# A change to a kernel

A Trainium2 kernel in Tile for eight cores. Each change is traced through the code before it is run; then its result is given, and at the end why.

## The inputs

From the reference program:

~~~python
kernel_name = 'mk_adaln_d1_jaxref_r4_ba4b26'
~~~

The reference program's inputs, by name, type and shape, before any split over the cores:

~~~text
L0_attn_inputs: bfloat16 [8, 1024, 256]
L0_attn_w_in: bfloat16 [768, 256]
L0_attn_w_out: bfloat16 [256, 256]
L0_attn_b_out: bfloat16 [256]
L0_ffn_W_r: bfloat16 [256, 256]
L0_ffn_W_k: bfloat16 [256, 256]
L0_ffn_W_v: bfloat16 [256, 256]
L0_ffn_mu_r: bfloat16 [256]
L0_ffn_mu_k: bfloat16 [256]
L0_c: bfloat16 [8, 256]
L0_wmod: bfloat16 [256, 1536]
~~~

## The kernel

This version passes the check below.

~~~python
import concourse.bass as bass
import concourse.tile as tile
from concourse import mybir
from concourse.libnrt import ArmIdentity, get_dma_mask_from_physical, logical_to_physical_core_id
BF = mybir.dt.bfloat16
F32 = mybir.dt.float32
ALU = mybir.AluOpType
ACT = mybir.ActivationFunctionType
AX = ("core_a", "core_b", "hbm")
NB = 8
H, HD = 16, 16
EPS = 1e-5
def input_shard_spec():
    return {"L0_attn_inputs": (AX, None, None), "L0_c": (AX, None)}
def _target(arm):
    base = arm.logical - arm.logical % 8
    phys = logical_to_physical_core_id(base)
    return phys, ArmIdentity(phys, n=128).pa
def kernel(tc, ins, outs):
    nc = tc.nc
    x_d, w_in_d, w_out_d, b_out_d = (ins[k] for k in ("L0_attn_inputs", "L0_attn_w_in", "L0_attn_w_out", "L0_attn_b_out"))
    wr_d, wk_d, wv_d = ins["L0_ffn_W_r"], ins["L0_ffn_W_k"], ins["L0_ffn_W_v"]
    mur_d, muk_d, c_d, wmod_d = ins["L0_ffn_mu_r"], ins["L0_ffn_mu_k"], ins["L0_c"], ins["L0_wmod"]
    out_d = outs[0]
    RING = 2
    LAG = 4
    import contextlib
    with contextlib.ExitStack() as st:
        cst = st.enter_context(tc.sbuf_pool(name="cst", bufs=1))
        wk = st.enter_context(tc.sbuf_pool(name="wk", bufs=8))
        pp = st.enter_context(tc.sbuf_pool(name="pp", bufs=LAG + 3))
        ps_s = st.enter_context(tc.psum_pool(name="ps_s", bufs=RING))
        ps_a = st.enter_context(tc.psum_pool(name="ps_a", bufs=1))
        ps_m = st.enter_context(tc.psum_pool(name="ps_m", bufs=7 - 2 * RING))
        st.enter_context(tc.manual_schedule())
        xs = cst.tile([128, NB, 256], BF, name="xs")
        xv = x_d[0, :, :].rearrange("(b p) d -> p b d", p=128)
        win = cst.tile([128, 6, 256], BF, name="win")
        wiv = w_in_d[:, :].rearrange("(k p) d -> p k d", p=128)
        wmod = cst.tile([128, 2, 1536], BF, name="wmod")
        wmv = wmod_d[:, :].rearrange("(k p) e -> p k e", p=128)
        ccol = cst.tile([128, 2], BF, name="ccol")
        bcol = cst.tile([128, 2], BF, name="bcol")
        mur = cst.tile([128, 2], BF, name="mur")
        muk = cst.tile([128, 2], BF, name="muk")
        wout = cst.tile([128, 2, 256], BF, name="wout")
        wr = cst.tile([128, 2, 256], BF, name="wr")
        wkk = cst.tile([128, 2, 256], BF, name="wkk")
        wv = cst.tile([128, 2, 256], BF, name="wv")
        nc.sync.dma_start(out=xs[:, 0:2, :], in_=xv[:, 0:2, :])
        nc.scalar.dma_start(out=ccol[:], in_=c_d[0, :].rearrange("(k p) -> p k", p=128))
        nc.sync.dma_start(out=win[:, 0:4, :], in_=wiv[:, 0:4, :])
        nc.sync.dma_start(out=wmod[:, :, 0:512], in_=wmv[:, :, 0:512])
        nc.sync.dma_start(out=win[:, 4:6, :], in_=wiv[:, 4:6, :])
        nc.sync.dma_start(out=xs[:, 2:4, :], in_=xv[:, 2:4, :])
        nc.sync.dma_start(out=wmod[:, :, 512:1536], in_=wmv[:, :, 512:1536])
        for t, d in ((bcol, b_out_d), (mur, mur_d), (muk, muk_d)):
            nc.sync.dma_start(out=t[:], in_=d[:].rearrange("(k p) -> p k", p=128))
        for t, d in ((wout, w_out_d), (wr, wr_d), (wkk, wk_d), (wv, wv_d)):
            nc.sync.dma_start(out=t[:], in_=d[:, :].rearrange("(k p) d -> p k d", p=128))
        nc.sync.dma_start(out=xs[:, 4:8, :], in_=xv[:, 4:8, :])
        onesb = cst.tile([128, 512], BF, name="onesb")
        nc.vector.memset(onesb[:], 1.0)
        ident = cst.tile([128, 128], BF, name="ident")
        nc.gpsimd.affine_select(out=ident[:], in_=onesb[:, 0:128], compare_op=ALU.is_equal, fill=0.0, base=0,
                                pattern=[[-1, 128]], channel_multiplier=1)
        neghalf = cst.tile([128, 4], F32, name="neghalf")
        nc.gpsimd.memset(neghalf[:], -0.5)
        hm4 = cst.tile([128, 4, 2], F32, name="hm4")
        nc.gpsimd.memset(hm4[:], 0.25)
        nc.gpsimd.affine_select(out=hm4[:], in_=hm4[:], compare_op=ALU.is_ge, fill=0.0, base=0,
                                pattern=[[-16, 4], [-64, 2]], channel_multiplier=1)
        nc.gpsimd.affine_select(out=hm4[:], in_=hm4[:], compare_op=ALU.is_ge, fill=0.0, base=15,
                                pattern=[[16, 4], [64, 2]], channel_multiplier=-1)
        hm = cst.tile([128, 4], F32, name="hm")
        nc.vector.tensor_reduce(out=hm[:], in_=hm4[:], op=ALU.max, axis=mybir.AxisListType.X)
        KT = cst.tile([128, 2, 1024], BF, name="KT")
        QM = cst.tile([128, NB, 2, 4, 128], BF, name="QM")
        V = cst.tile([128, NB, H, HD + 1], BF, name="V")
        h2T = cst.tile([128, 2, 1026], BF, name="h2T")
        xb = cst.tile([128, NB, 256], BF, name="xb")
        y = cst.tile([128, NB, 256], BF, name="y")
        rec = cst.tile([128, NB, H], F32, name="rec")
        recv = cst.tile([128, 8, NB, 256], BF, name="recv")
        wu = ps_s.tile([128, 512], F32, name="wu", tag="S")
        for _ in range(6):
            nc.tensor.matmul(wu[:], lhsT=onesb[:, 0:128], rhs=onesb[:], start=True, stop=True)
        sil = cst.tile([128, 2, 2], BF, name="sil")
        def mod_cols(lo, hi):
            pm = ps_m.tile([128, hi - lo], F32, name="pmod", tag="m")
            for m in range(lo, hi):
                for k in range(2):
                    for s in range(2):
                        nc.tensor.matmul(pm[:, m - lo:m - lo + 1], lhsT=wmod[:, k, m * 128:(m + 1) * 128],
                                         rhs=sil[:, k, s:s + 1], start=(k + s == 0), stop=(k + s == 2))
            return pm
        modT = cst.tile([128, 12], F32, name="modT")
        winT = cst.tile([128, 2, 768], BF, name="winT")
        def ln_stats(src, name):
            st6 = wk.tile([128, 6], F32, name=name + "st", tag=name + "st")
            nc.vector.bn_stats(out=st6[:], in_=src)
            mv = wk.tile([128, 2], F32, name=name + "mv", tag=name + "mv")
            nc.vector.bn_aggr(out=mv[:], in_=st6[:])
            ve = wk.tile([128, 1], F32, name=name + "ve", tag=name + "ve")
            nc.vector.tensor_scalar(out=ve[:], in0=mv[:, 1:2], scalar1=EPS, scalar2=None, op0=ALU.add)
            rs = wk.tile([128, 1], F32, name=name + "rs", tag=name + "rs")
            nc.gpsimd.tensor_tensor(out=rs[:], in0=ve[:], in1=neghalf[:, 0:1], op=ALU.pow)
            return mv[:, 0:1], rs[:]
        mv1 = cst.tile([128, NB, 2], F32, name="mv1")
        ve1 = cst.tile([128, NB], F32, name="ve1")
        rs1 = cst.tile([128, NB], F32, name="rs1")
        def ln1_moments(i):
            st6 = wk.tile([128, 6], F32, name="l1st", tag="l1st")
            nc.vector.bn_stats(out=st6[:], in_=xs[:, i, :])
            nc.vector.bn_aggr(out=mv1[:, i, :], in_=st6[:])
        def ln1_rstd(lo, hi):
            nc.vector.tensor_scalar(out=ve1[:, lo:hi], in0=mv1[:, lo:hi, 1], scalar1=EPS, scalar2=None, op0=ALU.add)
            nc.gpsimd.tensor_tensor(out=rs1[:, lo:hi], in0=ve1[:, lo:hi], in1=neghalf[:, 0:hi - lo], op=ALU.pow)
        def ln_apply(src, mv, rs, name):
            xn = wk.tile([128, 256], BF, name=name + "xn", tag=name + "xn")
            nc.vector.tensor_scalar(out=xn[:], in0=src, scalar1=mv, scalar2=rs, op0=ALU.subtract, op1=ALU.mult)
            return xn
        def to_T(xn, dst, sc, bi, name, act=False):
            pt = ps_m.tile([128, 2, 128], BF, name=name, tag="m")
            for k in range(2):
                nc.tensor.transpose(pt[:, k, :], xn[:, k * 128:(k + 1) * 128], ident[:])
            for k in range(2):
                if act and k == 0:
                    nc.scalar.activation(out=dst(k), in_=pt[:, k, :], func=ACT.Identity, scale=sc[:, k:k + 1], bias=bi[:, k:k + 1])
                else:
                    nc.vector.tensor_scalar(out=dst(k), in0=pt[:, k, :], scalar1=sc[:, k:k + 1], scalar2=bi[:, k:k + 1],
                                            op0=ALU.mult, op1=ALU.add)
        def prep(i, early=False):
            xn = ln_apply(xs[:, i, :], mv1[:, i, 0:1], rs1[:, i:i + 1], "l1")
            yield
            hT = wk.tile([128, 2, 128], BF, name="hT", tag="hT")
            to_T(xn, lambda k: hT[:, k, :], modT[:, 2:4], modT[:, 0:2], "phT", act=early)
            yield
            pk = ps_m.tile([128, 2, 2, 128], F32, name="pqk", tag="m")
            for s in range(2):
                for g in range(2):
                    for k in range(2):
                        nc.tensor.matmul(pk[:, s, g, :], lhsT=winT[:, k, s * 256 + g * 128:s * 256 + (g + 1) * 128], rhs=hT[:, k, :],
                                         start=(k == 0), stop=(k == 1))
            qT = wk.tile([128, 2, 128], BF, name="qT", tag="qT")
            nc.vector.tensor_copy(out=qT[:], in_=pk[:, 0, :, :])
            if early:
                nc.scalar.activation(out=KT[:, :, i * 128:(i + 1) * 128], in_=pk[:, 1, :, :], func=ACT.Copy)
            else:
                nc.vector.tensor_copy(out=KT[:, :, i * 128:(i + 1) * 128], in_=pk[:, 1, :, :])
            for e in range(4):
                nc.vector.tensor_scalar(out=QM[:, i, :, e, :], in0=qT[:], scalar1=hm[:, e:e + 1], scalar2=None, op0=ALU.mult)
            yield
            pv = ps_m.tile([128, 256], F32, name="pv", tag="m")
            for k in range(2):
                nc.tensor.matmul(pv[:], lhsT=hT[:, k, :], rhs=winT[:, k, 512:768], start=(k == 0), stop=(k == 1))
            nc.vector.tensor_copy(out=V[:, i, :, 0:HD], in_=pv[:].rearrange("p (h d) -> p h d", h=H))
            yield
        def ln1_late():
            for i in range(4, NB):
                ln1_moments(i)
                if i % 2:
                    yield
            ln1_rstd(4, NB)
            yield
        W = {}
        gates = cst.tile([128, 4], F32, name="gates")
        mus = cst.tile([128, 8], F32, name="mus")
        bbc = cst.tile([128, 256], BF, name="bbc")
        def weights2():
            pm = mod_cols(4, 12)
            nc.vector.tensor_copy(out=modT[:, 4:12], in_=pm[:])
            yield
            nc.vector.tensor_scalar(out=modT[:, 8:10], in0=modT[:, 8:10], scalar1=1.0, scalar2=None, op0=ALU.add)
            sgs, abs_ = [], []
            for o, m, f in ((0, 4, 1.0), (2, 10, 0.5)):
                sg = cst.tile([128, 2], F32, name=f"sg{o}")
                nc.vector.tensor_scalar(out=sg[:], in0=modT[:, m:m + 2], scalar1=0.0, scalar2=2.0 * f, op0=ALU.is_ge, op1=ALU.mult)
                ab = cst.tile([128, 2], F32, name=f"ab{o}")
                nc.vector.tensor_scalar(out=ab[:], in0=modT[:, m:m + 2], scalar1=-1.0, scalar2=0.25, op0=ALU.mult, op1=ALU.max)
                sgs.append(sg), abs_.append(ab)
            for o, m, f in ((0, 4, 1.0), (2, 10, 0.5)):
                nc.vector.tensor_tensor(out=abs_[o // 2][:], in0=modT[:, m:m + 2], in1=abs_[o // 2][:], op=ALU.max)
            for o, m in ((0, mur), (4, muk)):
                nc.vector.tensor_copy(out=mus[:, o:o + 2], in_=m[:])
                nc.vector.tensor_scalar(out=mus[:, o + 2:o + 4], in0=m[:], scalar1=-1.0, scalar2=1.0, op0=ALU.mult, op1=ALU.add)
            for o, m, f in ((0, 4, 1.0), (2, 10, 0.5)):
                nc.vector.scalar_tensor_tensor(out=gates[:, o:o + 2], in0=sgs[o // 2][:], scalar=-f, in1=abs_[o // 2][:], op0=ALU.add, op1=ALU.mult)
            yield
            bg = cst.tile([128, 2], F32, name="bg")
            nc.vector.tensor_tensor(out=bg[:], in0=bcol[:], in1=gates[:, 0:2], op=ALU.mult)
            bls = []
            for k in range(2):
                bl = cst.tile([128, 128], BF, name=f"bl{k}")
                nc.vector.tensor_scalar(out=bl[:], in0=onesb[:, 0:128], scalar1=bg[:, k:k + 1], scalar2=None, op0=ALU.mult)
                bls.append(bl)
            yield
            pb = ps_m.tile([128, 256], F32, name="pb", tag="m")
            for k in range(2):
                nc.tensor.matmul(pb[:, k * 128:(k + 1) * 128], lhsT=bls[k][:], rhs=ident[:], start=True, stop=True)
            nc.vector.tensor_copy(out=bbc[:], in_=pb[:])
            yield
            def tr(src, name):
                pt = ps_m.tile([128, 2, 256], BF, name=name, tag="m")
                for k in range(2):
                    for e in range(2):
                        nc.tensor.transpose(pt[:, k, e * 128:(e + 1) * 128], src[:, e, k * 128:(k + 1) * 128], ident[:])
                return pt
            for src, o, name in ((wout, 0, "woT"), (wv, 2, "wvT")):
                g = cst.tile([128, 2, 256], BF, name=name + "g")
                for e in range(2):
                    nc.vector.tensor_scalar(out=g[:, e, :], in0=src[:, e, :], scalar1=gates[:, o + e:o + e + 1], scalar2=None, op0=ALU.mult)
                yield
                pt = tr(g, name + "p")
                t = cst.tile([128, 2, 256], BF, name=name)
                nc.vector.tensor_copy(out=t[:], in_=pt[:])
                W[name] = t
                yield
            for src, o, name in ((wkk, 4, "wkT"), (wr, 0, "wrT")):
                pt = tr(src, name + "p")
                W[name] = [cst.tile([128, 2, 256], BF, name=f"{name}{s}") for s in range(2)]
                for s in range(2):
                    for k in range(2):
                        nc.vector.tensor_scalar(out=W[name][s][:, k, :], in0=pt[:, k, :], scalar1=mus[:, o + 2 * s + k:o + 2 * s + k + 1], scalar2=None, op0=ALU.mult)
                yield
        A = {}
        def normalise(i, acc):
            nc.vector.reciprocal(out=rec[:, i, :], in_=acc[:, :, HD])
            A[i] = cst.tile([128, H, HD], BF, name=f"A{i}")
            nc.vector.tensor_tensor(out=A[i][:], in0=acc[:, :, 0:HD], in1=rec[:, i, :].unsqueeze(2).to_broadcast([128, H, HD]), op=ALU.mult)
        def post(i, tail=False):
            pt = ps_m.tile([128, 2, 128], BF, name="paT", tag="m")
            Af = A[i][:].rearrange("p h d -> p (h d)")
            for k in range(2):
                nc.tensor.transpose(pt[:, k, :], Af[:, k * 128:(k + 1) * 128], ident[:])
            aT = wk.tile([128, 2, 128], BF, name="aT", tag="aT")
            nc.vector.tensor_copy(out=aT[:], in_=pt[:])
            nc.gpsimd.tensor_tensor(out=xb[:, i, :], in0=xs[:, i, :], in1=bbc[:], op=ALU.add)
            yield
            po = ps_m.tile([128, 256], F32, name="po", tag="m")
            for k in range(2):
                nc.tensor.matmul(po[:], lhsT=aT[:, k, :], rhs=W["woT"][:, k, :], start=(k == 0), stop=(k == 1))
            x1 = wk.tile([128, 256], BF, name="x1", tag="x1")
            nc.vector.tensor_tensor(out=x1[:], in0=po[:], in1=xb[:, i, :], op=ALU.add)
            stats = ln_stats(x1[:], "l2")
            yield 3
            xn = ln_apply(x1[:], *stats, "l2")
            yield
            o = 2 + i * 128
            to_T(xn, lambda k: h2T[:, k, o:o + 128], modT[:, 8:10], modT[:, 6:8], "ph2T", act=tail)
            yield
            pk = ps_m.tile([128, 2, 128], F32, name="pfk", tag="m")
            for d in range(2):
                n = 0
                for s in range(2):
                    for k in range(2):
                        nc.tensor.matmul(pk[:, d, :], lhsT=W["wkT"][s][:, k, d * 128:(d + 1) * 128], rhs=h2T[:, k, o - s:o - s + 128], start=(n == 0), stop=(n == 3))
                        n += 1
            kr = wk.tile([128, 2, 128], BF, name="kr", tag="kr")
            nc.vector.tensor_scalar(out=kr[:], in0=pk[:], scalar1=0.0, scalar2=None, op0=ALU.max)
            k2 = wk.tile([128, 2, 128], BF, name="k2", tag="k2")
            nc.vector.tensor_tensor(out=k2[:], in0=kr[:], in1=kr[:], op=ALU.mult)
            yield
            pr = ps_m.tile([128, 256], F32, name="pfr", tag="m")
            n = 0
            for s in range(2):
                for k in range(2):
                    nc.tensor.matmul(pr[:], lhsT=h2T[:, k, o - s:o - s + 128], rhs=W["wrT"][s][:, k, :], start=(n == 0), stop=(n == 3))
                    n += 1
            t = wk.tile([128, 256], BF, name="t", tag="t")
            nc.scalar.activation(out=t[:], in_=pr[:], func=ACT.Tanh, scale=0.5)
            yield
            pv = ps_m.tile([128, 256], F32, name="pfv", tag="m")
            for d in range(2):
                nc.tensor.matmul(pv[:], lhsT=k2[:, d, :], rhs=W["wvT"][:, d, :], start=(d == 0), stop=(d == 1))
            u = wk.tile([128, 256], BF, name="u", tag="u")
            nc.vector.scalar_tensor_tensor(out=u[:], in0=t[:], scalar=1.0, in1=pv[:], op0=ALU.add, op1=ALU.mult)
            nc.vector.tensor_tensor(out=y[:, i, :], in0=x1[:], in1=u[:], op=ALU.add)
            yield
        ov = out_d[:, :, :].rearrange("r (b p) d -> p r b d", p=128)
        with tc.collective(replica_groups=[list(range(8))], shared_outs=[recv[:]], sems=NB) as cc:
            def send(i):
                for arm in tc.SwitchCoreId([mybir.EngineType.Pool, mybir.EngineType.SP], n=128):
                    phys, pa = _target(arm)
                    r = arm.logical % 8
                    if r:
                        cc.remote_dma(recv[:, r, i, :], y[:, i, :], remote_sem=cc.sems[i], pid=pa.pnc, routing_id=pa.rid,
                                      dma_engine_mask=get_dma_mask_from_physical(int(arm), phys))
                    else:
                        if i == 0:
                            cc.wait_entry_barrier(synchronizes=[recv[:]])
                        tot = 0
                        for q in range(int(arm) // 8 * 8, int(arm) // 8 * 8 + 8):
                            if q != int(arm):
                                tot += bin(get_dma_mask_from_physical(q, int(arm))).count("1")
                        cc.wait_inc(cc.sems[i], tot, acquire=[recv[:, 1:8, i, :]])
                        nc.sync.dma_start(out=ov[:, 0, i, :], in_=y[:, i, :])
                        nc.sync.dma_start(out=ov[:, 1:8, i, :], in_=recv[:, 1:8, i, :])
            units = [(i, j, g) for i in range(NB) for j in [i] + list(range(i)) for g in range(2)]
            N = len(units)
            first_of = {i: min(n for n, x in enumerate(units) if x[0] == i) for i in range(NB)}
            last_of = {i: max(n for n, x in enumerate(units) if x[0] == i) for i in range(NB)}
            acc = {}
            pend = {}
            def scores(n):
                i, j, g = units[n]
                S = ps_s.tile([128, 2, 4, 128], F32, name="S", tag="S")
                for t in range(2):
                    b = 64 * t
                    nc.tensor.matmul(S[:, t], lhsT=KT[b:b + 64, g, j * 128:(j + 1) * 128], rhs=QM[b:b + 64, i, g],
                                     start=True, stop=True, tile_position=(b, 0))
                P = pp.tile([128, 8, 128], BF, name="P", tag="P")
                nc.scalar.activation(out=P[:], in_=S[:].rearrange("p t e q -> p (t e) q"), func=ACT.Exp)
                if j == i:
                    nc.gpsimd.affine_select(out=P[:], in_=P[:], compare_op=ALU.is_ge, fill=0.0, base=0,
                                            pattern=[[0, 8], [1, 128]], channel_multiplier=-1)
                pend[n] = P
            def values(n):
                i, j, g = units[n]
                P = pend.pop(n)
                if n == first_of[i]:
                    acc[i] = ps_a.tile([128, H, HD + 1], F32, name="acc", tag="acc")
                for e in range(8):
                    h = g * 8 + e
                    nc.tensor.matmul(acc[i][:, h, :], lhsT=P[:, e, :], rhs=V[:, j, h, :],
                                     start=(n == first_of[i] and e == 0), stop=(n == last_of[i] and e == 7), skip_group_check=True)
                if n == last_of[i]:
                    normalise(i, acc.pop(i))
            ln1_moments(0)
            th = cst.tile([128, 2], F32, name="th")
            nc.scalar.activation(out=th[:], in_=ccol[:], func=ACT.Tanh, scale=0.5)
            ch = cst.tile([128, 2], F32, name="ch")
            nc.vector.tensor_scalar(out=ch[:], in0=ccol[:], scalar1=0.5, scalar2=None, op0=ALU.mult)
            silf = cst.tile([128, 2], F32, name="silf")
            nc.vector.scalar_tensor_tensor(out=silf[:], in0=th[:], scalar=1.0, in1=ch[:], op0=ALU.add, op1=ALU.mult)
            nc.vector.tensor_copy(out=sil[:, :, 0], in_=silf[:])
            nc.vector.tensor_tensor(out=sil[:, :, 1], in0=silf[:], in1=sil[:, :, 0], op=ALU.subtract)
            ln1_moments(1)
            ln1_rstd(0, 2)
            nc.gpsimd.memset(V[:, :, :, HD:HD + 1], 1.0)
            nc.gpsimd.memset(h2T[:, :, 0:2], 0.0)
            pT = ps_s.tile([128, 4, 256], BF, name="pwT", tag="S")
            for e in range(4):
                for k in range(2):
                    nc.tensor.transpose(pT[:, e, k * 128:(k + 1) * 128], win[:, e, k * 128:(k + 1) * 128], ident[:])
            nc.scalar.activation(out=winT[:, :, 0:256].rearrange("p k (e f) -> p e k f", e=2),
                                 in_=pT[:, 0:2, :].rearrange("p e (k f) -> p e k f", k=2), func=ACT.Copy)
            xns = prep(0, True), prep(1, True)
            for x in xns:
                next(x)
            nc.vector.tensor_copy(out=winT[:, :, 256:512].rearrange("p k (e f) -> p e k f", e=2),
                                  in_=pT[:, 2:4, :].rearrange("p e (k f) -> p e k f", k=2))
            pm = mod_cols(0, 4)
            nc.vector.tensor_copy(out=modT[:, 0:2], in_=pm[:, 0:2])
            nc.vector.tensor_scalar(out=modT[:, 2:4], in0=pm[:, 2:4], scalar1=1.0, scalar2=None, op0=ALU.add)
            next(xns[0])
            next(xns[1])
            next(xns[0])
            pT2 = ps_s.tile([128, 2, 256], BF, name="pwT2", tag="S")
            for e in range(2):
                for k in range(2):
                    nc.tensor.transpose(pT2[:, e, k * 128:(k + 1) * 128], win[:, 4 + e, k * 128:(k + 1) * 128], ident[:])
            nc.scalar.activation(out=winT[:, :, 512:768].rearrange("p k (e f) -> p e k f", e=2),
                                 in_=pT2[:].rearrange("p e (k f) -> p e k f", k=2), func=ACT.Copy)
            scores(0)
            scores(1)
            next(xns[1])
            ln1_moments(2)
            ln1_moments(3)
            ln1_rstd(2, 4)
            for x in xns:
                for _ in x:
                    pass
            class Side:
                def __init__(self, name, gen, at):
                    self.name, self.gen, self.at = name, gen, at
            side = []
            done = set()
            sends = []
            def advance(x, now, gap):
                try:
                    w = next(x.gen)
                    x.at = now + max(gap, w or 0) if gap > 1 else now + 1
                except StopIteration:
                    side.remove(x)
                    done.add(x.name)
                    if x.name[0] == "o":
                        sends.append((now + 3, int(x.name[1:])))
            def step(now, rate, gap=2):
                ran = 0
                for x in list(side):
                    if ran < rate and x.at <= now and (x.name[0] != "o" or "w" in done):
                        advance(x, now, gap)
                        ran += 1
            def flush_sends(now):
                for x in list(sends):
                    if x[0] <= now:
                        send(x[1])
                        sends.remove(x)
            done |= {"p0", "p1"}
            for name, gen, at in (("p2", prep(2), 2), ("p3", prep(3), 3), ("l", ln1_late(), 6), ("w", weights2(), 5),
                                  ("p4", prep(4), 12), ("p5", prep(5), 18), ("p6", prep(6), 28), ("p7", prep(7), 42)):
                side.append(Side(name, gen, at))
            n = 2
            while n < N + LAG:
                if n < N:
                    i = units[n][0]
                    while i and f"p{i}" not in done:
                        advance([x for x in side if x.name == f"p{i}"][0], n, 1)
                    scores(n)
                if n >= LAG:
                    m = n - LAG
                    values(m)
                    if m == last_of[units[m][0]]:
                        side.append(Side(f"o{units[m][0]}", post(units[m][0], units[m][0] == NB - 1), n + 1))
                step(n, 2, 1 if n < 8 or n > 58 else 2)
                flush_sends(n)
                n += 1
            while side or sends:
                step(n, 3, 1)
                flush_sends(n)
                n += 1
~~~

## The check

Each version is built for the chip and then run in the instruction-level simulator with its race detector on. The run must end, and the outputs must be finite and agree with the reference within bounds. A version can fail by a data race, a semaphore race, a deadlock, NaN or inf, wrong values, a read of memory that it has not written, or a refusal by the build. The simulator fills memory that was never written with NaN and refuses most reads of bytes that still belong to an earlier tile. Tile gives a tile its slot at its first write; tiles of one tag take their slots in the order in which the code first writes them, while other ready work may be reordered; a deadlock over slots is found when the kernel is built. The race detector takes semaphore waits and drains, with what follows from them, as order. Queue order serves between TensorE's matmuls and transposes, except in the row-tile case below; on another engine it does not order a compute instruction's write after an earlier compute instruction's read, whatever the distance. It also counts as data races, when nothing orders them, two engines on one PSUM bank and 32-partition quadrant, reads included; two matmuls from different row tiles of one tiling mode into one bank and quadrant; and two Pool instructions in which different Q7 cores both read or both write the same 16 partitions, the cores being counted from each operand's start partition. A wait on an engine's compute instruction covers its earlier compute instructions. Most reads of SBUF or PSUM bytes last written under another tensor's name are refused, padding included.

## Change 1, to the kernel above

~~~diff
--- before.py
+++ after.py
@@ -23,6 +23,8 @@
     mur_d, muk_d, c_d, wmod_d = ins["L0_ffn_mu_r"], ins["L0_ffn_mu_k"], ins["L0_c"], ins["L0_wmod"]
     out_d = outs[0]
     RING = 2
+    DVE_RATE, PE_RATE = 0.9, 0.32
+    ACCS = 2
     LAG = 4
     import contextlib
     with contextlib.ExitStack() as st:
@@ -30,8 +32,8 @@
         wk = st.enter_context(tc.sbuf_pool(name="wk", bufs=8))
         pp = st.enter_context(tc.sbuf_pool(name="pp", bufs=LAG + 3))
         ps_s = st.enter_context(tc.psum_pool(name="ps_s", bufs=RING))
-        ps_a = st.enter_context(tc.psum_pool(name="ps_a", bufs=1))
-        ps_m = st.enter_context(tc.psum_pool(name="ps_m", bufs=7 - 2 * RING))
+        ps_a = st.enter_context(tc.psum_pool(name="ps_a", bufs=ACCS))
+        ps_m = st.enter_context(tc.psum_pool(name="ps_m", bufs=8 - ACCS - 2 * RING))
         st.enter_context(tc.manual_schedule())
         xs = cst.tile([128, NB, 256], BF, name="xs")
         xv = x_d[0, :, :].rearrange("(b p) d -> p b d", p=128)
@@ -74,6 +76,7 @@
                                 pattern=[[16, 4], [64, 2]], channel_multiplier=-1)
         hm = cst.tile([128, 4], F32, name="hm")
         nc.vector.tensor_reduce(out=hm[:], in_=hm4[:], op=ALU.max, axis=mybir.AxisListType.X)
+        hm3 = cst.tile([128, 2, 128], BF, name="hm3")
         KT = cst.tile([128, 2, 1024], BF, name="KT")
         QM = cst.tile([128, NB, 2, 4, 128], BF, name="QM")
         V = cst.tile([128, NB, H, HD + 1], BF, name="V")
@@ -132,10 +135,10 @@
                                             op0=ALU.mult, op1=ALU.add)
         def prep(i, early=False):
             xn = ln_apply(xs[:, i, :], mv1[:, i, 0:1], rs1[:, i:i + 1], "l1")
-            yield
+            yield 1, 0.5, 0.13
             hT = wk.tile([128, 2, 128], BF, name="hT", tag="hT")
             to_T(xn, lambda k: hT[:, k, :], modT[:, 2:4], modT[:, 0:2], "phT", act=early)
-            yield
+            yield 1, 0.66, 0.53
             pk = ps_m.tile([128, 2, 2, 128], F32, name="pqk", tag="m")
             for s in range(2):
                 for g in range(2):
@@ -148,21 +151,20 @@
                 nc.scalar.activation(out=KT[:, :, i * 128:(i + 1) * 128], in_=pk[:, 1, :, :], func=ACT.Copy)
             else:
                 nc.vector.tensor_copy(out=KT[:, :, i * 128:(i + 1) * 128], in_=pk[:, 1, :, :])
-            for e in range(4):
+                nc.gpsimd.tensor_tensor(out=QM[:, i, :, 3, :], in0=qT[:], in1=hm3[:], op=ALU.mult)
+                yield 1, 0.6, 0
+            for e in range(4 if early else 3):
                 nc.vector.tensor_scalar(out=QM[:, i, :, e, :], in0=qT[:], scalar1=hm[:, e:e + 1], scalar2=None, op0=ALU.mult)
-            yield
+            yield 1, 0.33, 0.26
             pv = ps_m.tile([128, 256], F32, name="pv", tag="m")
             for k in range(2):
                 nc.tensor.matmul(pv[:], lhsT=hT[:, k, :], rhs=winT[:, k, 512:768], start=(k == 0), stop=(k == 1))
             nc.vector.tensor_copy(out=V[:, i, :, 0:HD], in_=pv[:].rearrange("p (h d) -> p h d", h=H))
-            yield
         def ln1_late():
             for i in range(4, NB):
                 ln1_moments(i)
-                if i % 2:
-                    yield
+                yield 1, 0.45, 0
             ln1_rstd(4, NB)
-            yield
         W = {}
         gates = cst.tile([128, 4], F32, name="gates")
         mus = cst.tile([128, 8], F32, name="mus")
@@ -170,7 +172,7 @@
         def weights2():
             pm = mod_cols(4, 12)
             nc.vector.tensor_copy(out=modT[:, 4:12], in_=pm[:])
-            yield
+            yield 2, 0.85, 0
             nc.vector.tensor_scalar(out=modT[:, 8:10], in0=modT[:, 8:10], scalar1=1.0, scalar2=None, op0=ALU.add)
             sgs, abs_ = [], []
             for o, m, f in ((0, 4, 1.0), (2, 10, 0.5)):
@@ -186,7 +188,7 @@
                 nc.vector.tensor_scalar(out=mus[:, o + 2:o + 4], in0=m[:], scalar1=-1.0, scalar2=1.0, op0=ALU.mult, op1=ALU.add)
             for o, m, f in ((0, 4, 1.0), (2, 10, 0.5)):
                 nc.vector.scalar_tensor_tensor(out=gates[:, o:o + 2], in0=sgs[o // 2][:], scalar=-f, in1=abs_[o // 2][:], op0=ALU.add, op1=ALU.mult)
-            yield
+            yield 1, 0.45, 0
             bg = cst.tile([128, 2], F32, name="bg")
             nc.vector.tensor_tensor(out=bg[:], in0=bcol[:], in1=gates[:, 0:2], op=ALU.mult)
             bls = []
@@ -194,12 +196,12 @@
                 bl = cst.tile([128, 128], BF, name=f"bl{k}")
                 nc.vector.tensor_scalar(out=bl[:], in0=onesb[:, 0:128], scalar1=bg[:, k:k + 1], scalar2=None, op0=ALU.mult)
                 bls.append(bl)
-            yield
+            yield 2, 0.33, 0.13
             pb = ps_m.tile([128, 256], F32, name="pb", tag="m")
             for k in range(2):
                 nc.tensor.matmul(pb[:, k * 128:(k + 1) * 128], lhsT=bls[k][:], rhs=ident[:], start=True, stop=True)
             nc.vector.tensor_copy(out=bbc[:], in_=pb[:])
-            yield
+            yield 1, 0.4, 0
             def tr(src, name):
                 pt = ps_m.tile([128, 2, 256], BF, name=name, tag="m")
                 for k in range(2):
@@ -210,19 +212,19 @@
                 g = cst.tile([128, 2, 256], BF, name=name + "g")
                 for e in range(2):
                     nc.vector.tensor_scalar(out=g[:, e, :], in0=src[:, e, :], scalar1=gates[:, o + e:o + e + 1], scalar2=None, op0=ALU.mult)
-                yield
+                yield 1, 0.33, 0.26
                 pt = tr(g, name + "p")
                 t = cst.tile([128, 2, 256], BF, name=name)
                 nc.vector.tensor_copy(out=t[:], in_=pt[:])
                 W[name] = t
-                yield
+                yield 1, 0.4, 0
             for src, o, name in ((wkk, 4, "wkT"), (wr, 0, "wrT")):
                 pt = tr(src, name + "p")
                 W[name] = [cst.tile([128, 2, 256], BF, name=f"{name}{s}") for s in range(2)]
                 for s in range(2):
                     for k in range(2):
                         nc.vector.tensor_scalar(out=W[name][s][:, k, :], in0=pt[:, k, :], scalar1=mus[:, o + 2 * s + k:o + 2 * s + k + 1], scalar2=None, op0=ALU.mult)
-                yield
+                yield 1, 1.03, 0.26
         A = {}
         def normalise(i, acc):
             nc.vector.reciprocal(out=rec[:, i, :], in_=acc[:, :, HD])
@@ -236,19 +238,21 @@
             aT = wk.tile([128, 2, 128], BF, name="aT", tag="aT")
             nc.vector.tensor_copy(out=aT[:], in_=pt[:])
             nc.gpsimd.tensor_tensor(out=xb[:, i, :], in0=xs[:, i, :], in1=bbc[:], op=ALU.add)
-            yield
+            yield 1, 0.34, 0.26
             po = ps_m.tile([128, 256], F32, name="po", tag="m")
             for k in range(2):
                 nc.tensor.matmul(po[:], lhsT=aT[:, k, :], rhs=W["woT"][:, k, :], start=(k == 0), stop=(k == 1))
             x1 = wk.tile([128, 256], BF, name="x1", tag="x1")
             nc.vector.tensor_tensor(out=x1[:], in0=po[:], in1=xb[:, i, :], op=ALU.add)
+            if not tail:
+                yield 1, 0.5, 0
             stats = ln_stats(x1[:], "l2")
-            yield 3
+            yield 2, 0.26, 0
             xn = ln_apply(x1[:], *stats, "l2")
-            yield
+            yield 1, 0.5, 0.13
             o = 2 + i * 128
             to_T(xn, lambda k: h2T[:, k, o:o + 128], modT[:, 8:10], modT[:, 6:8], "ph2T", act=tail)
-            yield
+            yield 1, 0.33, 0.53
             pk = ps_m.tile([128, 2, 128], F32, name="pfk", tag="m")
             for d in range(2):
                 n = 0
@@ -259,8 +263,8 @@
             kr = wk.tile([128, 2, 128], BF, name="kr", tag="kr")
             nc.vector.tensor_scalar(out=kr[:], in0=pk[:], scalar1=0.0, scalar2=None, op0=ALU.max)
             k2 = wk.tile([128, 2, 128], BF, name="k2", tag="k2")
-            nc.vector.tensor_tensor(out=k2[:], in0=kr[:], in1=kr[:], op=ALU.mult)
-            yield
+            (nc.vector if tail else nc.gpsimd).tensor_tensor(out=k2[:], in0=kr[:], in1=kr[:], op=ALU.mult)
+            yield 1, 0, 0.53
             pr = ps_m.tile([128, 256], F32, name="pfr", tag="m")
             n = 0
             for s in range(2):
@@ -269,14 +273,13 @@
                     n += 1
             t = wk.tile([128, 256], BF, name="t", tag="t")
             nc.scalar.activation(out=t[:], in_=pr[:], func=ACT.Tanh, scale=0.5)
-            yield
+            yield 1, 0.34, 0.26
             pv = ps_m.tile([128, 256], F32, name="pfv", tag="m")
             for d in range(2):
                 nc.tensor.matmul(pv[:], lhsT=k2[:, d, :], rhs=W["wvT"][:, d, :], start=(d == 0), stop=(d == 1))
             u = wk.tile([128, 256], BF, name="u", tag="u")
             nc.vector.scalar_tensor_tensor(out=u[:], in0=t[:], scalar=1.0, in1=pv[:], op0=ALU.add, op1=ALU.mult)
-            nc.vector.tensor_tensor(out=y[:, i, :], in0=x1[:], in1=u[:], op=ALU.add)
-            yield
+            (nc.vector if tail else nc.gpsimd).tensor_tensor(out=y[:, i, :], in0=x1[:], in1=u[:], op=ALU.add)
         ov = out_d[:, :, :].rearrange("r (b p) d -> p r b d", p=128)
         with tc.collective(replica_groups=[list(range(8))], shared_outs=[recv[:]], sems=NB) as cc:
             def send(i):
@@ -327,6 +330,7 @@
                 if n == last_of[i]:
                     normalise(i, acc.pop(i))
             ln1_moments(0)
+            ln1_rstd(0, 1)
             th = cst.tile([128, 2], F32, name="th")
             nc.scalar.activation(out=th[:], in_=ccol[:], func=ACT.Tanh, scale=0.5)
             ch = cst.tile([128, 2], F32, name="ch")
@@ -336,9 +340,10 @@
             nc.vector.tensor_copy(out=sil[:, :, 0], in_=silf[:])
             nc.vector.tensor_tensor(out=sil[:, :, 1], in0=silf[:], in1=sil[:, :, 0], op=ALU.subtract)
             ln1_moments(1)
-            ln1_rstd(0, 2)
+            ln1_rstd(1, 2)
             nc.gpsimd.memset(V[:, :, :, HD:HD + 1], 1.0)
             nc.gpsimd.memset(h2T[:, :, 0:2], 0.0)
+            nc.vector.tensor_copy(out=hm3[:].rearrange("p k q -> p (k q)"), in_=hm[:, 3:4].to_broadcast([128, 256]))
             pT = ps_s.tile([128, 4, 256], BF, name="pwT", tag="S")
             for e in range(4):
                 for k in range(2):
@@ -346,8 +351,7 @@
             nc.scalar.activation(out=winT[:, :, 0:256].rearrange("p k (e f) -> p e k f", e=2),
                                  in_=pT[:, 0:2, :].rearrange("p e (k f) -> p e k f", k=2), func=ACT.Copy)
             xns = prep(0, True), prep(1, True)
-            for x in xns:
-                next(x)
+            next(xns[0])
             nc.vector.tensor_copy(out=winT[:, :, 256:512].rearrange("p k (e f) -> p e k f", e=2),
                                   in_=pT[:, 2:4, :].rearrange("p e (k f) -> p e k f", k=2))
             pm = mod_cols(0, 4)
@@ -356,15 +360,16 @@
             next(xns[0])
             next(xns[1])
             next(xns[0])
-            pT2 = ps_s.tile([128, 2, 256], BF, name="pwT2", tag="S")
+            next(xns[1])
+            scores(0)
+            next(xns[1])
+            scores(1)
+            pT2 = ps_m.tile([128, 2, 256], BF, name="pwT2", tag="m")
             for e in range(2):
                 for k in range(2):
                     nc.tensor.transpose(pT2[:, e, k * 128:(k + 1) * 128], win[:, 4 + e, k * 128:(k + 1) * 128], ident[:])
-            nc.scalar.activation(out=winT[:, :, 512:768].rearrange("p k (e f) -> p e k f", e=2),
-                                 in_=pT2[:].rearrange("p e (k f) -> p e k f", k=2), func=ACT.Copy)
-            scores(0)
-            scores(1)
-            next(xns[1])
+            nc.vector.tensor_copy(out=winT[:, :, 512:768].rearrange("p k (e f) -> p e k f", e=2),
+                                  in_=pT2[:].rearrange("p e (k f) -> p e k f", k=2))
             ln1_moments(2)
             ln1_moments(3)
             ln1_rstd(2, 4)
@@ -372,51 +377,55 @@
                 for _ in x:
                     pass
             class Side:
-                def __init__(self, name, gen, at):
-                    self.name, self.gen, self.at = name, gen, at
+                def __init__(self, name, gen, at, dve=0.3, pe=0.0):
+                    self.name, self.gen, self.at, self.dve, self.pe = name, gen, at, dve, pe
             side = []
-            done = set()
+            done = {"p0", "p1"}
             sends = []
-            def advance(x, now, gap):
+            credit = [0.0, 0.0]
+            def advance(x, now):
+                credit[0] -= x.dve
+                credit[1] -= x.pe
                 try:
-                    w = next(x.gen)
-                    x.at = now + max(gap, w or 0) if gap > 1 else now + 1
+                    w, x.dve, x.pe = next(x.gen)
+                    x.at = now + w
                 except StopIteration:
                     side.remove(x)
                     done.add(x.name)
                     if x.name[0] == "o":
                         sends.append((now + 3, int(x.name[1:])))
-            def step(now, rate, gap=2):
-                ran = 0
+            def step(now):
                 for x in list(side):
-                    if ran < rate and x.at <= now and (x.name[0] != "o" or "w" in done):
-                        advance(x, now, gap)
-                        ran += 1
+                    if x.at <= now and (x.name[0] != "o" or "w" in done) and credit[0] > 0 and (x.pe == 0 or credit[1] > 0):
+                        advance(x, now)
             def flush_sends(now):
                 for x in list(sends):
                     if x[0] <= now:
                         send(x[1])
                         sends.remove(x)
-            done |= {"p0", "p1"}
-            for name, gen, at in (("p2", prep(2), 2), ("p3", prep(3), 3), ("l", ln1_late(), 6), ("w", weights2(), 5),
+            for name, gen, at in (("p2", prep(2), 2), ("p3", prep(3), 3), ("w", weights2(), 6), ("l", ln1_late(), 6),
                                   ("p4", prep(4), 12), ("p5", prep(5), 18), ("p6", prep(6), 28), ("p7", prep(7), 42)):
                 side.append(Side(name, gen, at))
             n = 2
             while n < N + LAG:
+                credit[0] = min(credit[0] + DVE_RATE, 1.2)
+                credit[1] = min(credit[1] + PE_RATE, 0.6)
                 if n < N:
                     i = units[n][0]
                     while i and f"p{i}" not in done:
-                        advance([x for x in side if x.name == f"p{i}"][0], n, 1)
+                        advance([x for x in side if x.name == f"p{i}"][0], n)
                     scores(n)
                 if n >= LAG:
                     m = n - LAG
                     values(m)
                     if m == last_of[units[m][0]]:
-                        side.append(Side(f"o{units[m][0]}", post(units[m][0], units[m][0] == NB - 1), n + 1))
-                step(n, 2, 1 if n < 8 or n > 58 else 2)
+                        credit[0] -= 0.5
+                        side.append(Side(f"o{units[m][0]}", post(units[m][0], units[m][0] == NB - 1), n + 1, 0.2, 0.13))
+                step(n)
                 flush_sends(n)
                 n += 1
             while side or sends:
-                step(n, 3, 1)
+                credit[:] = 9.0, 9.0
+                step(n)
                 flush_sends(n)
                 n += 1
~~~

### Trace

**Step 1. Inventory of the hunks.**
- Constants: `DVE_RATE, PE_RATE = 0.9, 0.32` and `ACCS = 2`.
- Pools: `ps_a` goes from 1 to 2 bufs and `ps_m` from 3 to 2.
- New tile `hm3` [128,2,128] bf16, written by a broadcast `tensor_copy` of `hm[:, 3:4]`.
- `prep`: yields become triples. When not early, Pool writes `QM[:, i, :, 3, :]`, followed by an extra yield. The last yield is dropped.
- `ln1_late`: one yield per block, none after `ln1_rstd(4, NB)`.
- `weights2`: triples only.
- `post`: triples, an extra yield before `ln_stats`, and `k2` and `y` on Pool unless tail.
- Prologue: `ln1_rstd` split into (0,1) and (1,2), new order of `next` and `scores`, and `pT2` moved from tag "S" to tag "m".
- Driver: `Side` gains costs, `advance` and `step` use a credit pair, and "w" now stands before "l" in the list.

**Step 2. Do the PSUM banks fit?** S is 2·4·128·4 = 4096 bytes, two banks, times RING 2 = 4. `acc` is 16·17·4 = 1088 bytes, one bank, times 2 = 2. `ps_m` gets 8−2−4 = 2 banks; its largest tile, `pqk`, is 512·4 = 2048 bytes, one bank. The total is 8, so it fits.

**Step 3. Can two "m" slots deadlock?** The question is whether any "m" tile stays open over a yield. `phT`, `pqk`, `pv`, `po`, `paT`, `ph2T`, `pfk`, `pfr`, `pfv`, `pb` and the `tr` tiles are each filled and read between two yields. `pmod` is read right after `mod_cols`, and `pT2` is copied at once. No tile waits for a reader issued behind a later allocation. Tag "S" runs wu, pwT, S0, S1; the second reader of `pT`, the copy into `winT[:, :, 256:512]`, is issued before `scores(0)`. This closes.

**Step 4. Is the new prologue in data order?** The `next` calls give xn0, then (after the modT writes) hT0, xn1, pqk0/KT0/QM0, hT1, `scores(0)`, pqk1, `scores(1)`. Units 0 and 1 are (0,0,0) and (0,0,1), which need only KT and QM of block 0. The early branch still writes all four e through `range(4 if early else 3)`. `ln1_rstd(0, 1)` and `ln1_rstd(1, 2)` precede their `ln_apply`. The final loop over `xns` runs the two `pv` pieces after winT 512:768. In order.

**Step 5. Are the new Pool operands legal?** `qT`, `hm3`, `QM`, `kr`, `k2`, `x1`, `u` and `y` are all SBUF. The Trainium skill's PSUM page bars GpSimd from PSUM only, and `u`, which reads `pv` in PSUM, stays on the vector engine. `hm3` is written in full, 256 columns, before any late prep starts. Legal.

**Step 6. Does every generator yield a triple?** `w, x.dve, x.pe = next(x.gen)` needs three values. All yields in `prep`, `ln1_late`, `weights2` and `post` were rewritten. Yes.

**Step 7. Does "l" finish before "p4" begins?** `prep(4)` begins with `ln_apply(xs[:, i, :], mv1[:, i, 0:1], rs1[:, i:i + 1], "l1")`. Columns 4 to 7 of `rs1` are written only by `ln1_rstd(4, NB)`, which runs in the fifth advance of "l": four advances each end in `yield 1, 0.45, 0`. Nothing in `step` ties p4 to l; only `"w" in done` is tested, and only for names starting with "o". The order therefore rests on credits. Block last units are 1, 5, 11, 19. Values below are (DVE, PE) credit.
- n=2: (0.9, 0.32). p2 costs 0.3, leaving 0.6.
- n=3: (1.2, 0.6). p2 0.5/0.13 and p3 0.3, leaving (0.4, 0.47).
- n=4: (1.2, 0.6). p2 0.66/0.53 and p3 0.5/0.13, leaving (0.04, −0.06).
- n=5: (0.94, 0.26). `values(1)` ends block 0, −0.5; p2 0.6, leaving −0.16.
- n=6: (0.74, 0.58). p2 forced, 0.33/0.26, done; p3 0.66/0.53, leaving (−0.25, −0.21).
- n=7: (0.65, 0.11). p3 0.6; w 0.3 (at becomes 9), leaving −0.25.
- n=8: (0.65, 0.43). p3 0.33/0.26, done; l first advance 0.3: moments(4). Leaves 0.02.
- n=9: 0.92. `values(5)` takes 0.5; w 0.85, leaving −0.43. l is blocked.
- n=10: 0.47. w 0.45 (at becomes 12), leaving 0.02; l second advance: moments(5), leaving −0.43.
- n=11: 0.47. l third advance: moments(6), leaving 0.02.
- n=12: (0.92, 0.6). w 0.33/0.13, leaving 0.59; l fourth advance 0.45: moments(7), leaving 0.14. p4 has at = 12, dve 0.3, pe 0, and 0.14 > 0, so it advances.

At n=12 p4 issues its `ln_apply` on `rs1[:, 4:5]`, while "l" reaches `ln1_rstd(4, NB)` only at a later n. The closest margin on the way is 0.02, far above rounding.

**Step 8. What does that read meet?** `rs1` is a cst tile of its own name. The writes so far cover columns 0:1, 1:2 and 2:4, so its slot exists, yet column 4 has never been written. Dependencies follow code order, so the later Pool write is placed after the vector read rather than before it. `mv1[:, 4, :]` was written at n=8, so only the rstd is missing. The read finds the NaN fill and would carry it into xn, hT, KT and V of block 4.

**Step 9. Remaining places.** p5 (18), p6 and p7 start later. In `post`, o0 stays ahead of o1 in the list with equal waits, so the barrier in `send(0)` comes first. wk has 8 bufs, and the tags of `prep` and `post` have at most eight tiles each, so no slot there is reused.

**Step 10. Weighing.** The read of `rs1[:, 4:5]` ahead of its only writer is fixed by code order, so it occurs on every schedule. It should be met as a read of never-written memory; a report as NaN is the second reading, since the fill is NaN. No earlier fault was found.

Verdict before the run: it reads memory that it has not written, or goes out of bounds (chance of passing: 4 in 100).

### Result

The version read memory that it had not written, or went out of bounds.

~~~text
concourse.bass_interp.WorkerFailure: Worker process crashed during simulation: 1 (exit code 1), 2 (exit code 1), 3 (exit code 1), 4 (exit code 1), 5 (exit code 1), 6 (exit code 1), 7 (exit code 1), 8 (exit code 1)
Worker 1 raised RuntimeError: Attempt to read data for sbuf tensor rs1_173 (id: 36) accessed memory that's uninitialized
(The other workers' errors are in this exception's `raised`, and on stderr.)
~~~

## Trying a fix

Step 7 found this fault: `rs1_173` is the tile `rs1`, whose column 4 `prep(4)` reads at n=12 before `ln1_rstd(4, NB)` is issued. All 8 workers stop; only worker 1's error is printed. A repair must hold p4 to p7 until "l" is in `done`.

~~~diff
--- before.py
+++ after.py
@@ -397,5 +397,6 @@
             def step(now):
                 for x in list(side):
-                    if x.at <= now and (x.name[0] != "o" or "w" in done) and credit[0] > 0 and (x.pe == 0 or credit[1] > 0):
+                    ready = (x.name[0] != "o" or "w" in done) and (x.name not in ("p4", "p5", "p6", "p7") or "l" in done)
+                    if x.at <= now and ready and credit[0] > 0 and (x.pe == 0 or credit[1] > 0):
                         advance(x, now)
             def flush_sends(now):
~~~

At n=13 the DVE credit is 1.04; "w" takes 0.4 and "l" 0.45, so `ln1_rstd(4, NB)` is issued and p4 follows it in the same pass. The forced advance in the main loop ignores the new test, but first asks for p4 at n=20, after "l" is done. No tile or bank is added. The remaining risk is a fault in later blocks, in the sends or in the numbers that the early stop hid. Chance of passing: 86 in 100.

The patched version passed the check.

The run confirms that nothing else in change 1 fails this check; the patched version was not run on a chip. The test cures the fault and gives up one step: p4 starts at n=13 instead of n=12. "A repair must hold p4 to p7" is too strong: calling `ln1_rstd(i, i + 1)` after each `ln1_moments(i)` in `ln1_late` would, by the count, also serve (not run).

## Why change 1 failed

The check decides the case: bytes must be written before they are read, and credit is no such order. In the passing kernel "l" stood before "w" and advanced without credit, so its third advance issued the rstd at n=8, before p4 could start.

By the code a chip would be harmed too: block 4 would be normalised with leftover SBUF bytes (not run).

The trace in hindsight. The forecast was right, by the real cause. Step 7 decided it: its credit ledger from n=2 to n=12, recounted, agrees at every entry, and step 8 followed the read to column 4. The result settles step 10's doubt between a refused read and NaN: the simulator refused the read. Steps 2 to 6 and 9 found no fault, which agrees with the pass of the patched version. No step rested on left-out lines.

To carry over. When a fixed schedule of generators is replaced by budgets, count the budget by hand to the first trip of each consumer, and check that the producer's piece that writes what this trip reads, here `ln1_rstd(4, NB)`, was issued earlier or is tested by name.
